# Group-normalised multi-head attention with LoRA weights and relative position terms

A Trainium2 kernel in raw Bass, and a series of changes to it. Each change is traced through the code, then its result is given.

`prepare` merges the LoRA factors into the weights and splits the weights into fp16 high and low parts; `attend` then runs 32 pairs of images through group normalisation, Q, K and V products, scores with relative-position terms, softmax, the product with V and the output projection. Each engine walks its own order list through `sequence`, so steps of neighbouring pairs are interleaved in rounds. Matrix products land in a PSUM `ring` of five banks whose reuse is computed by `ring_plan`, while the scores and the attention output have their own banks. Probabilities and values are split into fp16 high and low parts, padded with zeros, and transposed by DMA from the SP queue before the product with V. Everything across engines is ordered by counting semaphores, and the Pool engine zeroes the padded buffers at the start.

## The inputs

The reference program's inputs, by name, type and shape:

~~~text
x: float32 [64, 14, 14, 768]
L0_conv_qkv_w: float32 [2304, 768]
L0_conv_qkv_b: float32 [2304]
L0_conv_proj_w: float32 [768, 768]
L0_conv_proj_b: float32 [768]
L0_conv_la_q: float32 [4, 768]
L0_conv_lb_q: float32 [768, 4]
L0_conv_la_v: float32 [4, 768]
L0_conv_lb_v: float32 [768, 4]
L0_conv_rel_pos_h: float32 [27, 64]
L0_conv_rel_pos_w: float32 [27, 64]
~~~

## The kernel

This version passes the check below. Parts that the changes do not touch are left out, as marked.

~~~python
from contextlib import ExitStack
import concourse.bass as bass
from concourse import mybir
F32 = mybir.dt.float32
F16 = mybir.dt.float16
U32 = mybir.dt.uint32
ALU = mybir.AluOpType
ACT = mybir.ActivationFunctionType
AX = mybir.AxisListType
RMAX = bass.bass_isa.ReduceOp.max
B, H, W, C = 64, 14, 14, 768
NH, HD = 12, 64
LORA = 4
GROUPS = 32
EPS = 1e-5
PAIRS = B // 2
TOK = H * W
HALF = TOK // 2
ROWS = 112
KEYS = 128
BANKS = 5
NT = 2 * TOK
CT = C // 128
HP = NH // 2
GP = C // GROUPS
SW = H * 2 * HP
RC = 3
RCH = (H + RC - 1) // RC
YS = 2
HEADS_A = 5
REL_ONE = 4096.0
REL_EXP = float(8.0 / REL_ONE)
SCALE = HD ** -0.5
def each(kind, old, *ks):
    return [(kind, old, k) for k in ks]
PE_ORDER = (
# ... lines 37 to 47 left out
    + each("S", 0, 11) + each("P", 0, 9) + each("K", -1, 0) + each("Y", 1, 5) + each("Z", 1, 4))
def soft(u):
    return each("N", 0, u) + each("T", 0, u)
ACT_ORDER = (
    each("Y", 2, 5) + each("U", -1, 1) + soft(0) + each("V", 0, 0)
    + each("K", 0, 1) + each("P", 1, 11) + soft(1) + each("V", 0, 1)
    + each("Y", 1, 0) + each("I", -1, 0) + each("N", 0, 2) + each("K", 0, 2) + each("T", 0, 2) + each("I", -1, 1)
    + each("Y", 1, 1) + each("P", 0, 1) + soft(3) + each("Y", 1, 2)
    + each("V", 0, 2) + soft(4) + each("K", 0, 3)
    + each("Q", -1, 0) + each("P", 0, 3) + soft(5) + each("V", 0, 3) + each("LD", -2, 0)
    + each("Q", -1, 1) + each("N", 0, 6) + each("K", 0, 4) + each("T", 0, 6)
    + each("Q", -1, 2) + each("P", 0, 5) + soft(7) + each("V", 0, 4)
    + each("Q", -1, 3) + soft(8) + each("Q", -1, 4)
    + each("Q", -1, 5) + each("P", 0, 7) + each("N", 0, 9) + each("K", 0, 5) + each("T", 0, 9) + each("R", -1, 0)
    + each("Y", 1, 3)
    + each("R", -1, 1, 2) + each("N", 0, 10) + each("R", -1, 3, 4) + each("T", 0, 10) + each("V", 0, 5)
    + each("Y", 1, 4) + each("U", -2, 0) + each("P", 0, 9) + each("N", 0, 11) + each("K", -1, 0) + each("T", 0, 11))
DVE_ORDER = (
    each("S", 0, 0) + each("Z", 2, 4) + soft(0) + each("V", 0, 0) + each("Z", 2, 5) + each("D", -1, 1)
    + each("S", 0, 1) + each("G", -1, 1) + each("K", 0, 1) + each("P", 1, 11) + each("E", -1, 0) + soft(1)
    + each("G", -1, 2) + each("V", 0, 1) + each("H", -1, 0)
    + each("S", 0, 2) + each("H", -1, 1) + each("N", 0, 2) + each("K", 0, 2) + each("T", 0, 2) + each("L", -1, 0)
    + each("S", 0, 3) + each("Z", 1, 0) + each("P", 0, 1) + each("L", -1, 1) + soft(3)
    + each("S", 0, 4) + each("V", 0, 2) + each("Z", 1, 1) + soft(4) + each("K", 0, 3)
    + each("S", 0, 5) + each("Z", 1, 2) + each("Q", -1, 0) + each("P", 0, 3) + soft(5) + each("V", 0, 3)
    + each("S", 0, 6) + each("Q", -1, 1) + each("N", 0, 6) + each("K", 0, 4) + each("T", 0, 6) + each("A", -2, 0)
    + each("S", 0, 7) + each("Q", -1, 2) + each("P", 0, 5) + soft(7) + each("V", 0, 4) + each("A", -2, 1)
    + each("S", 0, 8) + each("Q", -1, 3) + each("G", -2, 0) + soft(8) + each("Q", -1, 4) + each("B", -2, 0)
    + each("S", 0, 9) + each("Q", -1, 5) + each("P", 0, 7) + each("N", 0, 9) + each("K", 0, 5) + each("T", 0, 9)
    + each("R", -1, 0)
    + each("S", 0, 10) + each("R", -1, 1, 2) + each("N", 0, 10) + each("R", -1, 3, 4) + each("T", 0, 10) + each("V", 0, 5)
    + each("S", 0, 11) + each("Z", 1, 3) + each("P", 0, 9) + each("N", 0, 11) + each("K", -1, 0) + each("T", 0, 11)
    + each("B", -2, 1) + each("D", -2, 0))
POOL_ORDER = each("G", -1, 1)
SP_ORDER = (
# ... lines 83 to 94 left out
PER_PAIR = {"Q": 6, "K": 6, "V": 6, "R": RCH, "Y": 6, "Z": 6, "G": 3}
def sequence(order, pairs):
    return [(kind, q - old, k) for q in range(-2, pairs + 2) for kind, old, k in order if 0 <= q - old < pairs]
def ring_plan(pairs):
    users = [step for step in sequence(PE_ORDER, pairs) if step[0] in PER_PAIR]
    bank = {step: n % BANKS for n, step in enumerate(users)}
    user_before = {step: users[n - BANKS] for n, step in enumerate(users) if n >= BANKS}
    return bank, user_before
def wait(eng, sem, count):
    if count > 0:
        eng.wait_ge(sem, count)
def build(nc, x, qkv_w, qkv_b, proj_w, proj_b, la_q, lb_q, la_v, lb_v, rel_h, rel_w, out, pairs=PAIRS):
    V, A, T, G = nc.vector, nc.scalar, nc.tensor, nc.gpsimd
    with ExitStack() as keep:
        def sb(stack, name, shape, dt):
            return stack.enter_context(nc.sbuf_tensor(name, shape, dt))
# ... lines 111 to 126 left out
        x_in = keep.enter_context(nc.semaphore("x_in"))
# ... lines 128 to 131 left out
def prepare(nc, g):
# ... lines 133 to 135 left out
    NR = 2 * H - 1
    with ExitStack() as own:
# ... lines 138 to 151 left out
        ring = own.enter_context(nc.psum_tensor("prep_ring", [128, 4, 512], F32))
        lora_ps = own.enter_context(nc.psum_tensor("lora_ps", [128, 4, 512], F32))
        sem = lambda name: own.enter_context(nc.semaphore(name))
# ... lines 155 to 167 left out
        def _(sp):
            sp.dma_start(la[:, 0, :], g["la_q"]).then_inc(lora_in, 16)
            sp.dma_start(la[:, 1, :], g["la_v"]).then_inc(lora_in, 16)
            sp.dma_start(lb[:, 0], g["lb_q"].rearrange("(p j) r -> p j r", j=CT)).then_inc(lora_in, 16)
            sp.dma_start(lb[:, 1], g["lb_v"].rearrange("(p j) r -> p j r", j=CT)).then_inc(lora_in, 16)
            for i, src in ((0, g["qkv_w"][0:C]), (1, g["qkv_w"][C:2 * C]), (2, g["qkv_w"][2 * C:3 * C]),
                           (3, g["proj_w"])):
                sp.dma_start(stage[:, CT * i:CT * i + CT, :],
                             src.rearrange("(j p) c -> p j c", p=128)).then_inc(w_in[i], 16)
            sp.dma_start(g["x_sb"][:, :, :], g["x_rows"][0]).then_inc(g["x_in"], 16)
        @block.scalar
        def _(act):
            act.dma_start(bias[:, 0:18], g["qkv_b"].rearrange("(j p) -> p j", p=128),
                          allow_slow_non_contiguous=True).then_inc(small_in, 16)
            act.dma_start(bias[:, 18:24], g["proj_b"].rearrange("(j p) -> p j", p=128),
                          allow_slow_non_contiguous=True).then_inc(small_in, 16)
            for copy in range(2):
                act.dma_start(rel[:, 0, copy, :], g["rel_h"]).then_inc(small_in, 16)
                act.dma_start(rel[:, 1, copy, :], g["rel_w"]).then_inc(small_in, 16)
            act.wait_ge(scaled, 1)
            for n, (grp, t, j0) in enumerate(turns):
                act.wait_ge(turned, n + 1)
                A.activation(w_hi[:, t, 128 * j0:128 * j0 + 384], ring[:, n % 4, 0:384], ACT.Copy,
                             scale=inv[:, grp:grp + 1]).then_inc(hi_made, 1)
            act.wait_ge(rel_ps_done, 1)
            for ax in range(2):
                A.activation(rel16[:, 0, ax, :], lora_ps[:, ax, 0:TOK], ACT.Copy,
                             scale=inv[:, 4:5]).then_inc(rel_hi_made, 1)
        @block.gpsimd
        def _(pool):
            count = [0]
            def step(ins):
                count[0] += 1
                ins.then_inc(pool_step, 1)
                pool.wait_ge(pool_step, count[0])
            step(G.memset(ident[:, :], 0.0))
            step(G.affine_select(out=ident[:, :], in_=ident[:, :], compare_op=ALU.not_equal, fill=1.0, base=0,
                                 pattern=[[-1, 128]], channel_multiplier=1))
            step(G.memset(gmean[:, :], 1.0 / (GP * TOK)))
            step(G.memset(pick[:, :, :], 0.0))
            step(G.affine_select(out=pick[:, :, :], in_=pick[:, :, :], compare_op=ALU.not_equal, fill=1.0,
                                 base=1 - H, pattern=[[-1, H], [1, H]], channel_multiplier=1))
            step(G.memset(onehot[:, :], 0.0))
            for quad in range(4):
                view = onehot[:, :].rearrange("p (h w) -> p h w", h=H)
                pattern = [[-1, H], [0, W]] if quad % 2 == 0 else [[0, H], [-1, W]]
                for part in range(2):
                    step(G.affine_select(out=view, in_=view, compare_op=ALU.not_equal, fill=REL_ONE,
                                         base=-(32 * quad + 16 * part), pattern=pattern, channel_multiplier=1))
            step(G.memset(mask[:, :], 0.0))
            for at in range(16, 128, 16):
                step(G.affine_select(out=mask[:, :], in_=mask[:, :], compare_op=ALU.is_ge,
                                     fill=float(at // 16 % 2), base=at - 1, pattern=[[0, 1]],
                                     channel_multiplier=-1))
            G.memset(mx[:, :], 0.0).then_inc(consts_made, 1)
            pool.wait_ge(maxima, 1)
            G.partition_all_reduce(top[:, :], mx[:, :], 128, RMAX).then_inc(reduced, 1)
        @block.vector
        def _(dve):
            count = [0]
            def step(ins):
                count[0] += 1
                ins.then_inc(dve_step, 1)
                dve.wait_ge(dve_step, count[0])
# ... lines 232 to 235 left out
            def maximum(i):
                V.tensor_reduce(mx[:, i:i + 1], stage[:, CT * i:CT * i + CT, :], AX.XY, ALU.max,
                                apply_absolute_value=True)
# ... lines 239 to 266 left out
            step(V.tensor_tensor(mx[:, 0:3], mx[:, 0:3], bmx[:, 0:3], ALU.max))
            V.tensor_scalar(mx[:, :], mx[:, :], 1e-30, None, ALU.max).then_inc(maxima, 1)
            dve.wait_ge(reduced, 1)
            step(V.tensor_tensor(pw[:, :].bitcast(U32), top[:, :].bitcast(U32), expo[:, :], ALU.bitwise_and))
# ... lines 271 to 282 left out
            for n, (grp, t, j0) in enumerate(turns):
                dve.wait_ge(hi_made, n + 1)
                V.scalar_tensor_tensor(w_lo[:, t, 128 * j0:128 * j0 + 384], ring[:, n % 4, 0:384],
                                       inv[:, grp:grp + 1], w_hi[:, t, 128 * j0:128 * j0 + 384],
                                       ALU.mult, ALU.subtract).then_inc(lo_made, 1)
            for ax in range(2):
                dve.wait_ge(rel_hi_made, ax + 1)
                V.scalar_tensor_tensor(rel16[:, 1, ax, :], lora_ps[:, ax, 0:TOK], inv[:, 4:5],
                                       rel16[:, 0, ax, :], ALU.mult, ALU.subtract).then_inc(rel_lo_made, 1)
            dve.wait_ge(rel_lo_made, 2)
            for part, table in enumerate((rt_hi, rt_lo)):
# ... lines 294 to 298 left out
        @block.tensor
        def _(pe):
            pe.wait_ge(lora_in, 16 * 4)
            pe.wait_ge(pool_step, 2)
            for which in range(2):
                for j in range(CT):
                    last = T.transpose(ring[0:LORA, 2 * which + j // 4, 128 * (j % 4):128 * (j % 4) + 128],
                                       lb[:, which, j, :], ident[:, :])
            last.then_inc(lb_turned, 1)
            pe.wait_ge(lbT_made, 4)
            for n, j in enumerate(lora_tiles):
                if n >= 2:
                    pe.wait_ge(merged, n - 1)
                which, jj = n // CT, n % CT
                for half in range(2):
                    last = T.matmul(lora_ps[:, 2 * (n % 2) + half, 0:384],
                                    lbT[:, which, 128 * jj:128 * jj + 128],
                                    la[:, which, 384 * half:384 * half + 384], start=True, stop=True)
                last.then_inc(lora_done, 1)
            pe.wait_ge(merged, 12)
            pe.wait_ge(small_in, 16 * 6)
            pe.wait_ge(pool_step, 5)
            for ax in range(2):
                last = T.matmul(lora_ps[:, ax, 0:TOK], rel[:, ax, :, :].rearrange("r c d -> r (c d)"),
                                pick[:, :, :].rearrange("r a b -> r (a b)"), start=True, stop=True)
            last.then_inc(rel_ps_done, 1)
            pe.wait_ge(w_in[1], 16)
            pe.wait_ge(w_in[3], 16)
            for n, (grp, t, j0) in enumerate(turns):
                if n >= 4:
                    pe.wait_ge(lo_made, n - 3)
                for i in range(3):
                    last = T.transpose(ring[:, n % 4, 128 * i:128 * i + 128],
                                       stage[:, j0 + i, 128 * t:128 * t + 128], ident[:, :])
                last.then_inc(turned, 1)
def attend(nc, g, pairs):
# ... lines 335 to 342 left out
    with ExitStack() as own:
        S = lambda name, shape, dt: sb(own, name, shape, dt)
        sem = lambda name: own.enter_context(nc.semaphore(name))
# ... lines 346 to 351 left out
        qw_hi, qw_lo = columns[:, 0], columns[:, 1]
        squares = xs[0:HALF].rearrange("p a b c -> p (a b c)").bitcast(F32).rearrange("p (b c) -> p b c", b=4)
        k_hi = S("k_hi", [128, 2, NT], F16)
        k_lo = S("k_lo", [128, 2, NT], F16)
        rel_sb = S("rel_sb", [128, HP, NT], F16)
        rel_q = S("rel_q", [128, HP, NT], F16)
        rel_part = S("rel_part", [128, 2, RC * SW], F16)
        v_split = S("v_split", [128, 2, 2, 4, KEYS], F16)
        v_tok = S("v_tok", [128, 2, 2, 4, 128], F16)
        prob = S("prob", [HALF, 2, 2, TOK], F32)
        split = S("split", [ROWS, 2, 2, 2, 2, 2, KEYS], F16)
        turned = S("turned", [128, 2, 2, 2, 2, 2, ROWS], F16)
        o_hi = S("o_hi", [128, 2, HP, NT], F16)
        o_lo = S("o_lo", [128, 2, HP, NT], F16)
# ... lines 366 to 369 left out
        row_sum = S("row_sum", [HALF, 2, 4], F32)
        row_inv = S("row_inv", [HALF, 2, 4], F32)
        sums = S("sums", [HALF, 2, GROUPS], F32)
        mean = S("mean", [HALF, 2, GROUPS], F32)
# ... lines 374 to 377 left out
        diagonal = S("diagonal", [2 * GROUPS, 2 * GROUPS], F32)
        ones = S("ones", [2 * GROUPS, HALF], F32)
        ring = own.enter_context(nc.psum_tensor("ring", [128, BANKS, 512], F32))
        score = own.enter_context(nc.psum_tensor("score", [128, 2, 512], F32))
        o_ps = own.enter_context(nc.psum_tensor("o_ps", [128, 512], F32))
        y_in = [sem(f"y_in{i}") for i in range(YS)]
        y_out = [sem(f"y_out{i}") for i in range(YS)]
        rel_copied_a, rel_copied_b = sem("rel_copied_a"), sem("rel_copied_b")
        done = {k: sem(f"done_{k}") for k in PER_PAIR}
        read = {k: sem(f"read_{k}") for k in PER_PAIR}
        hi_made = {k: sem(f"hi_made_{k}") for k in ("Q", "K", "V", "R")}
        scores_done, neg_max_made, exps_done = sem("scores_done"), sem("neg_max_made"), sem("exps_done")
        head0_hi_made, head1_hi_made, split_made = sem("head0_hi_made"), sem("head1_hi_made"), sem("split_made")
        pads_zeroed, sp_go = sem("pads_zeroed"), sem("sp_go")
        v_in = [sem("v_in0"), sem("v_in1")]
        turned_in = [sem("turned_in0"), sem("turned_in1")]
        pv_done, o_hi_made, o_lo_made = sem("pv_done"), sem("o_hi_made"), sem("o_lo_made")
        row_max_made, row_inv_made = sem("row_max_made"), sem("row_inv_made")
        minus_half_made = sem("minus_half_made")
        summed, centred, squared = sem("summed"), sem("centred"), sem("squared")
        inv_dev_made, diagonal_made = sem("inv_dev_made"), sem("diagonal_made")
        normed, xs_hi_made, xs_lo_made, xn_in = sem("normed"), sem("xs_hi_made"), sem("xs_lo_made"), sem("xn_in")
        bank_of, user_before = ring_plan(pairs)
        block = own.enter_context(nc.Block())
        @block.sync
        def _(sp):
            def copy_rel(heads, copied):
                for head in range(2):
                    for ax in range(2):
                        at = 64 * head + 32 * ax
                        sp.dma_start(rel_q[at:at + 32, heads],
                                     rel_sb[64 * ax + 32 * head:64 * ax + 32 * head + 32, heads]).then_inc(copied, 16)
            for kind, p, k in sequence(SP_ORDER, pairs):
                if kind == "CA":
                    wait(sp, read["R"], RCH * p + RCH)
                    wait(sp, scores_done, 12 * (p - 1) + 2 * HEADS_A)
                    copy_rel(slice(0, HEADS_A), rel_copied_a)
                elif kind == "CB":
                    wait(sp, read["R"], RCH * p + RCH)
                    wait(sp, scores_done, 12 * p)
                    copy_rel(slice(HEADS_A, HP), rel_copied_b)
                elif kind == "VT":
                    wait(sp, read["V"], 6 * p + k + 1)
                    sp.sem_inc(sp_go, 1)
                    if 12 * p + 2 * k - 2 > 0:
                        wait(sp, pv_done, 12 * p + 2 * k - 2)
                        sp.sem_inc(sp_go, 1)
                    sp.dma_start_transpose(v_tok[:, k % 2].rearrange("p a b d -> p (a b) d"),
                                           v_split[:, k % 2].rearrange("d a b k -> d (a b k)")).then_inc(v_in[k % 2], 16)
                elif kind == "T":
                    wait(sp, split_made, 12 * p + k + 1)
                    sp.sem_inc(sp_go, 1)
                    sp.dma_start_transpose(turned[:, k % 2].rearrange("p a b c d r -> p (a b c d) r"),
                                           split[:, k % 2].rearrange("r a b c d k -> r (a b c d k)")
                                           ).then_inc(turned_in[k % 2], 16)
                elif kind == "XT":
                    part, image = k // 2, k % 2
                    wait(sp, xs_lo_made if part else xs_hi_made, 2 * p + image + 1)
                    sp.sem_inc(sp_go, 1)
                    sp.dma_start_transpose(xn[:, p % 2, part, 2 * image:2 * image + 2].rearrange("p b c r -> p (b c) r"),
                                           xs[0:ROWS, part, 2 * image:2 * image + 2].rearrange("r b c -> r (b c)")
                                           ).then_inc(xn_in, 16)
                elif kind == "ST":
                    wait(sp, read["Z"], 6 * p + k + 1)
                    sp.dma_start(out_rows[p][:, :, 128 * k:128 * k + 128], y_sb[:, k % YS]).then_inc(y_out[k % YS], 16)
                elif kind == "LY":
                    wait(sp, y_out[k % YS], 16 * (CT // YS) * p + 16 * (k // YS))
                    sp.dma_start(y_sb[:, k % YS], x_rows[p][:, :, 128 * k:128 * k + 128]).then_inc(y_in[k % YS], 16)
            for slot in range(YS):
                sp.wait_ge(y_out[slot], 16 * (CT // YS) * pairs)
        @block.tensor
        def _(pe):
            for step in sequence(PE_ORDER, pairs):
                kind, p, k = step
                par = p % 2
                if kind in PER_PAIR:
                    bank = bank_of[step]
                    if step in user_before:
                        before, p_before, k_before = user_before[step]
                        wait(pe, read[before], PER_PAIR[before] * p_before + k_before + 1)
                if kind in ("Q", "K", "V"):
                    j = CT * "QKV".index(kind) + k
                    for c in range(CT):
                        if kind == "Q" and k == 0 and c == 0:
                            wait(pe, xn_in, 64 * p + 64)
                        for part, (w, xx) in enumerate(((w_hi, 0), (w_hi, 1), (w_lo, 0))):
                            last = T.matmul(ring[:, bank, 0:NT], w[:, c, 128 * j:128 * j + 128],
# ... lines 465 to 467 left out
                elif kind == "R":
                    if k == 0:
                        wait(pe, read["Q"], 6 * p + 6)
                    T.matmul(ring[:, bank, 0:2], w_hi[:, 0, 0:128], w_hi[:, 0, 0:2], start=True, stop=True)
                    n_rows = min(RC, H - RC * k)
# ... lines 473 to 488 left out
                elif kind == "S":
                    hp, image = k // 2, k % 2
                    if k == 0:
                        wait(pe, rel_copied_a, 64 * p + 64)
                    if k == 2 * HEADS_A:
                        wait(pe, rel_copied_b, 64 * p + 64)
                    wait(pe, read["K"], 6 * p + hp + 1)
                    wait(pe, exps_done, 12 * p + k)
                    c0 = TOK * image
                    keys = slice(c0, c0 + TOK)
                    for half in range(2):
                        qs = slice(c0 + HALF * half, c0 + HALF * half + HALF)
                        to = slice(TOK * half, TOK * half + TOK)
                        for part, (stat, kk) in enumerate((
                                (q_hi[:, par, hp], k_hi[:, hp % 2, keys]), (q_lo[:, par, hp], k_hi[:, hp % 2, keys]),
                                (q_hi[:, par, hp], k_lo[:, hp % 2, keys]), (rel_q[:, hp], onehot))):
                            for head in range(2):
                                rows = slice(64 * head, 64 * head + 64)
                                last = T.matmul(score[0:HALF, head, to], stat[rows, qs], kk[rows, :],
                                                start=(part == 0), stop=(part == 3))
                    last.then_inc(scores_done, 1)
                elif kind == "P":
                    hp, image = k // 2, k % 2
                    wait(pe, turned_in[image], 96 * p + 16 * hp + 16)
                    wait(pe, v_in[hp % 2], 48 * p + 16 * (hp // 2) + 16)
                    if image == 0:
                        wait(pe, o_lo_made, 6 * p + hp)
                    c0 = TOK * image
                    for kh in range(2):
                        for part, (vv, pp) in enumerate(((0, 0), (0, 1), (1, 0))):
                            for head in range(2):
                                rows = slice(64 * head, 64 * head + 64)
                                last = T.matmul(o_ps[rows, c0:c0 + TOK], v_tok[0:HALF, hp % 2, vv, 2 * image + kh, rows],
                                                turned[0:HALF, image, pp, head, :, kh, 0:HALF],
                                                start=(kh == 0 and part == 0), stop=(kh == 1 and part == 2))
                    last.then_inc(pv_done, 1)
                elif kind == "Y":
                    if k == 0:
                        wait(pe, o_lo_made, 6 * p + 6)
                    j = 3 * CT + k
                    for c in range(HP):
                        for part, (w, oo) in enumerate(((w_hi, o_hi), (w_hi, o_lo), (w_lo, o_hi))):
                            last = T.matmul(ring[:, bank, 0:NT], w[:, c, 128 * j:128 * j + 128], oo[:, par, c, :],
                                            start=(c == 0 and part == 0), stop=(c == HP - 1 and part == 2))
                    last.then_inc(done[kind], 1)
                elif kind == "Z":
                    wait(pe, read["Y"], 6 * p + k + 1)
                    for i in range(4):
                        last = T.transpose(ring[0:HALF, bank, 128 * i:128 * i + 128],
                                           yT[:, HALF * i:HALF * i + HALF], ident[:, :])
                    last.then_inc(done[kind], 1)
                elif kind == "G":
                    if k < 2:
                        wait(pe, summed, 4 * p + 2 * k + 2)
                    else:
                        wait(pe, diagonal_made, p + 1)
                    both = sums[:, :, :].rearrange("p n g -> p (n g)")
                    if k == 0:
                        last = T.matmul(ring[0:HALF, bank, 0:2 * GROUPS], gmean[:, :], both, start=True, stop=True)
                    elif k == 1:
                        last = T.matmul(ring[0:2 * GROUPS, bank, 0:1], both, gmean[:, 0:1], start=True, stop=True)
                    else:
                        last = T.matmul(ring[0:HALF, bank, 0:2 * GROUPS], ones[:, :], diagonal[:, :], start=True, stop=True)
                    last.then_inc(done[kind], 1)
        @block.scalar
        def _(act):
            act.wait_ge(pads_zeroed, 4)
            for step in sequence(ACT_ORDER, pairs):
                kind, p, k = step
                par = p % 2
                bank = bank_of[step] if kind in PER_PAIR else 0
                if kind == "LD":
                    if p > 0:
                        wait(act, xs_lo_made, 2 * p)
                        act.dma_start(x_sb[:, :, :], x_rows[p]).then_inc(x_in, 16)
                elif kind in ("Q", "K"):
                    wait(act, done[kind], 6 * p + k + 1)
                    j = CT * "QK".index(kind) + k
                    to = q_hi[:, par, k, :] if kind == "Q" else k_hi[:, k % 2, :]
                    last = A.activation(to, ring[:, bank, 0:NT], ACT.Identity, bias=bias[:, j:j + 1])
                    if kind == "Q":
                        by_column = ring[:, bank, 0:NT].rearrange("p (a w) -> p w a", w=W)
                        last = A.activation(qw_hi[:, k], by_column, ACT.Identity, bias=bias[:, j:j + 1])
                    last.then_inc(hi_made[kind], 1)
                elif kind == "V":
                    wait(act, done[kind], 6 * p + k + 1)
                    A.activation(v_split[:, k % 2, 0, :, 0:HALF],
                                 ring[:, bank, 0:NT].rearrange("p (a k) -> p a k", a=4),
                                 ACT.Copy).then_inc(hi_made[kind], 1)
                elif kind == "R":
                    wait(act, done[kind], RCH * p + k + 1)
                    wait(act, read["R"], RCH * p + k - 1)
                    n_rows = min(RC, H - RC * k)
                    n = SW * n_rows
                    A.activation(rel_part[0:64, k % 2, 0:n], ring[0:64, bank, 0:n], ACT.Copy,
                                 scale=rel_hi_scale[0:64, :])
                    A.activation(rel_part[64:128, k % 2, 0:n],
                                 ring[64:128, bank, 0:n].rearrange("p (i x) -> p x i", i=n_rows), ACT.Copy,
                                 scale=rel_hi_scale[64:128, :]).then_inc(hi_made[kind], 1)
                elif kind == "N":
                    wait(act, neg_max_made, 12 * p + k + 1)
                    for i in range(4):
                        head, half = i // 2, i % 2
                        last = A.activation(prob[:, head, half, :], score[0:HALF, head, TOK * half:TOK * half + TOK],
                                            ACT.Exp, bias=neg_max[:, k % 2, i:i + 1], scale=exp_scale[0:HALF, :],
                                            accum_out=row_sum[:, k % 2, i:i + 1])
                    last.then_inc(exps_done, 1)
                elif kind == "T":
                    wait(act, row_inv_made, 12 * p + k + 1)
                    wait(act, pv_done, 12 * p + k - 1)
                    for half in range(2):
                        last = A.activation(split[0:HALF, k % 2, 0, 0, half, :, 0:HALF],
                                            prob[:, 0, half, :].rearrange("p (a k) -> p a k", a=2),
                                            ACT.Copy, scale=row_inv[:, k % 2, half:half + 1])
                    last.then_inc(head0_hi_made, 1)
                elif kind == "P":
                    hp = k // 2
                    wait(act, pv_done, 12 * p + k + 1)
                    A.activation(o_hi[:, par, hp, :], o_ps[:, 0:NT], ACT.Identity,
                                 bias=bias[:, 2 * CT + hp:2 * CT + hp + 1]).then_inc(o_hi_made, 1)
                elif kind == "Y":
                    wait(act, done[kind], 6 * p + k + 1)
                    wait(act, done["Z"], 6 * p + k)
                    A.activation(yT[:, :], ring[:, bank, 0:NT], ACT.Identity,
                                 bias=bias[:, 3 * CT + k:3 * CT + k + 1],
                                 scale=y_scale[:, :]).then_inc(read["Y"], 1)
                elif kind == "U":
                    wait(act, centred, 2 * p + k + 1)
                    wait(act, done["R"], RCH * p)
                    two = slice(2 * k, 2 * k + 2)
                    A.activation(squares[:, two], x_sb[:, two, :], ACT.Square).then_inc(squared, 1)
                elif kind == "I":
                    wait(act, normed, 2 * p + k + 1)
                    two = slice(2 * k, 2 * k + 2)
                    A.activation(xs[0:HALF, 0, two], x_sb[:, two, :], ACT.Copy).then_inc(xs_hi_made, 1)
        @block.gpsimd
        def _(pool):
            G.memset(split[:, :, :, :, :, :, :].rearrange("r s a b c d k -> r (s a b c d k)"), 0.0).then_inc(pads_zeroed, 1)
            G.memset(v_split[:, :, :, :, :].rearrange("p s a b k -> p (s a b k)"), 0.0).then_inc(pads_zeroed, 1)
            G.memset(xs[:, :, :, :].rearrange("p a b c -> p (a b c)"), 0.0).then_inc(pads_zeroed, 1)
            G.memset(ones[:, :], 1.0).then_inc(pads_zeroed, 1)
            G.memset(minus_half[:, :], -0.5).then_inc(minus_half_made, 1)
            pool.wait_ge(minus_half_made, 1)
            for kind, p, k in sequence(POOL_ORDER, pairs):
                wait(pool, read["G"], 3 * p + 2)
                G.tensor_tensor(inv_dev[:, :], var_eps[:, :], minus_half[:, :], ALU.pow).then_inc(inv_dev_made, 1)
        @block.vector
        def _(dve):
            dve.wait_ge(pads_zeroed, 4)
            for step in sequence(DVE_ORDER, pairs):
                kind, p, k = step
                par = p % 2
                bank = bank_of[step] if kind in PER_PAIR else 0
                if kind in ("Q", "K"):
                    wait(dve, hi_made[kind], 6 * p + k + 1)
                    j = CT * "QK".index(kind) + k
                    hi, lo = ((q_hi[:, par, k, :], q_lo[:, par, k, :]) if kind == "Q"
                              else (k_hi[:, k % 2, :], k_lo[:, k % 2, :]))
                    last = V.scalar_tensor_tensor(lo, ring[:, bank, 0:NT], bias[:, j:j + 1], hi, ALU.add, ALU.subtract)
                    if kind == "Q":
                        by_column = ring[:, bank, 0:NT].rearrange("p (a w) -> p w a", w=W)
# ... lines 650 to 652 left out
                elif kind == "V":
                    wait(dve, hi_made[kind], 6 * p + k + 1)
                    V.tensor_tensor(v_split[:, k % 2, 1, :, 0:HALF],
                                    ring[:, bank, 0:NT].rearrange("p (a k) -> p a k", a=4),
                                    v_split[:, k % 2, 0, :, 0:HALF], ALU.subtract).then_inc(read[kind], 1)
                elif kind == "R":
                    if k == 0:
# ... lines 660 to 666 left out
                    V.scalar_tensor_tensor(to.rearrange("p g i w -> p g (i w)"),
                                           ring[0:64, bank, 0:n].rearrange("p (g w) -> p g w", w=wide),
                                           rel_scale[0:64, :],
                                           rel_part[0:64, k % 2, 0:n].rearrange("p (g w) -> p g w", w=wide),
                                           ALU.mult, ALU.subtract)
                    to = rel_sb[64:128, :, :].rearrange("p a (b h w) -> p (a b h) w", b=2, h=H)[:, :, lines]
                    last = V.scalar_tensor_tensor(to, ring[64:128, bank, 0:n].rearrange("p (i x) -> p x i", i=n_rows),
                                                  rel_scale[64:128, :],
                                                  rel_part[64:128, k % 2, 0:n].rearrange("p (x i) -> p x i", i=n_rows),
                                                  ALU.mult, ALU.subtract)
                    last.then_inc(read[kind], 1)
                elif kind == "S":
                    wait(dve, scores_done, 12 * p + k + 1)
                    V.tensor_reduce(row_max[:, k % 2, :],
                                    score[0:HALF, :, 0:2 * TOK].rearrange("p a (b k) -> p a b k", b=2),
                                    AX.X, ALU.max).then_inc(row_max_made, 1)
                    wait(dve, row_max_made, 12 * p + k + 1)
                    V.tensor_scalar(neg_max[:, k % 2, :], row_max[:, k % 2, :], neg_scale[0:HALF, :], None,
                                    ALU.mult).then_inc(neg_max_made, 1)
                elif kind == "N":
                    wait(dve, exps_done, 12 * p + k + 1)
                    V.reciprocal(row_inv[:, k % 2, :], row_sum[:, k % 2, :]).then_inc(row_inv_made, 1)
                    wait(dve, row_inv_made, 12 * p + k + 1)
                    wait(dve, turned_in[k % 2], 96 * p + 16 * (k // 2))
                    for half in range(2):
                        last = V.tensor_scalar(split[0:HALF, k % 2, 0, 1, half, :, 0:HALF],
                                               prob[:, 1, half, :].rearrange("p (a k) -> p a k", a=2),
                                               row_inv[:, k % 2, 2 + half:3 + half], None, ALU.mult)
                    last.then_inc(head1_hi_made, 1)
                elif kind == "T":
                    for head in (1, 0):
                        wait(dve, head1_hi_made if head else head0_hi_made, 12 * p + k + 1)
                        for half in range(2):
                            last = V.scalar_tensor_tensor(
                                split[0:HALF, k % 2, 1, head, half, :, 0:HALF],
                                prob[:, head, half, :].rearrange("p (a k) -> p a k", a=2),
                                row_inv[:, k % 2, 2 * head + half:2 * head + half + 1],
                                split[0:HALF, k % 2, 0, head, half, :, 0:HALF], ALU.mult, ALU.subtract)
                    last.then_inc(split_made, 1)
                elif kind == "P":
                    hp = k // 2
                    wait(dve, o_hi_made, 6 * p + hp + 1)
                    V.scalar_tensor_tensor(o_lo[:, par, hp, :], o_ps[:, 0:NT], bias[:, 2 * CT + hp:2 * CT + hp + 1],
# ... lines 710 to 721 left out
                elif kind == "D":
                    wait(dve, squared, 2 * p + k + 1)
                    two = slice(2 * k, 2 * k + 2)
                    V.tensor_reduce(sums[:, k, :], squares[:, two].rearrange("p b (g c) -> p g b c", c=GP),
                                    AX.XY, ALU.add).then_inc(summed, 1)
                elif kind == "G" and k == 1:
                    wait(dve, done["G"], 3 * p + 2)
                    V.tensor_scalar(var_eps[:, :], ring[0:2 * GROUPS, bank, 0:1], EPS, None,
                                    ALU.add).then_inc(read["G"], 1)
                elif kind == "E":
                    wait(dve, inv_dev_made, p + 1)
                    V.tensor_scalar(diagonal[:, :], ident[0:2 * GROUPS, 0:2 * GROUPS], inv_dev[:, :], None,
                                    ALU.mult).then_inc(diagonal_made, 1)
                elif kind == "G":
                    wait(dve, done["G"], 3 * p + k + 1)
# ... lines 737 to 751 left out
_INS = ["x", "L0_conv_qkv_w", "L0_conv_qkv_b", "L0_conv_proj_w", "L0_conv_proj_b", "L0_conv_la_q",
        "L0_conv_lb_q", "L0_conv_la_v", "L0_conv_lb_v", "L0_conv_rel_pos_h", "L0_conv_rel_pos_w"]
def kernel(**inputs):
# ... lines 755 to 759 left out
    for name in _INS:
        a = np.ascontiguousarray(inputs[name])
        arrays[f"in_{name}"] = a
        args.append(nc.dram_tensor(f"in_{name}", a.shape, mybir.dt.from_np(a.dtype), kind="ExternalInput").ap())
    args.append(nc.dram_tensor("out_0", (B, H, W, C), F32, kind="ExternalOutput").ap())
# ... lines 765 to 768 left out
~~~

## The check

Each version is built for the chip and then run in the instruction-level simulator with its race detector on. The run must end, and the outputs must be finite and agree with the reference within bounds. A version can fail by a data race (a PSUM bank conflict among them), a semaphore race, a deadlock, NaN or inf, wrong values, a read of memory that it has not written, or a refusal by the build. The simulator fills memory that was never written with NaN and refuses most reads of bytes that still belong to an earlier tile.

## Change 1, to the kernel above

~~~diff
--- before.py
+++ after.py
@@ -63,7 +63,7 @@
     + each("R", -1, 1, 2) + each("N", 0, 10) + each("R", -1, 3, 4) + each("T", 0, 10) + each("V", 0, 5)
     + each("Y", 1, 4) + each("U", -2, 0) + each("P", 0, 9) + each("N", 0, 11) + each("K", -1, 0) + each("T", 0, 11))
 DVE_ORDER = (
-    each("S", 0, 0) + each("Z", 2, 4) + soft(0) + each("V", 0, 0) + each("Z", 2, 5) + each("D", -1, 1)
+    each("S", 0, 0) + each("D", -1, 1) + soft(0) + each("V", 0, 0) + each("Z", 2, 4, 5)
     + each("S", 0, 1) + each("G", -1, 1) + each("K", 0, 1) + each("P", 1, 11) + each("E", -1, 0) + soft(1)
     + each("G", -1, 2) + each("V", 0, 1) + each("H", -1, 0)
     + each("S", 0, 2) + each("H", -1, 1) + each("N", 0, 2) + each("K", 0, 2) + each("T", 0, 2) + each("L", -1, 0)
@@ -388,7 +388,8 @@
         hi_made = {k: sem(f"hi_made_{k}") for k in ("Q", "K", "V", "R")}
         scores_done, neg_max_made, exps_done = sem("scores_done"), sem("neg_max_made"), sem("exps_done")
         head0_hi_made, head1_hi_made, split_made = sem("head0_hi_made"), sem("head1_hi_made"), sem("split_made")
-        pads_zeroed, sp_go = sem("pads_zeroed"), sem("sp_go")
+        xs_zeroed, v_zeroed, split_zeroed, ones_made = sem("xs_zeroed"), sem("v_zeroed"), sem("split_zeroed"), sem("ones_made")
+        sp_go = sem("sp_go")
         v_in = [sem("v_in0"), sem("v_in1")]
         turned_in = [sem("turned_in0"), sem("turned_in1")]
         pv_done, o_hi_made, o_lo_made = sem("pv_done"), sem("o_hi_made"), sem("o_lo_made")
@@ -541,6 +542,8 @@
                     if k < 2:
                         wait(pe, summed, 4 * p + 2 * k + 2)
                     else:
+                        if p == 0:
+                            pe.wait_ge(ones_made, 1)
                         wait(pe, diagonal_made, p + 1)
                     both = sums[:, :, :].rearrange("p n g -> p (n g)")
                     if k == 0:
@@ -552,7 +555,6 @@
                     last.then_inc(done[kind], 1)
         @block.scalar
         def _(act):
-            act.wait_ge(pads_zeroed, 4)
             for step in sequence(ACT_ORDER, pairs):
                 kind, p, k = step
                 par = p % 2
@@ -572,6 +574,8 @@
                     last.then_inc(hi_made[kind], 1)
                 elif kind == "V":
                     wait(act, done[kind], 6 * p + k + 1)
+                    if p == 0 and k == 0:
+                        act.wait_ge(v_zeroed, 1)
                     A.activation(v_split[:, k % 2, 0, :, 0:HALF],
                                  ring[:, bank, 0:NT].rearrange("p (a k) -> p a k", a=4),
                                  ACT.Copy).then_inc(hi_made[kind], 1)
@@ -595,12 +599,15 @@
                     last.then_inc(exps_done, 1)
                 elif kind == "T":
                     wait(act, row_inv_made, 12 * p + k + 1)
+                    if p == 0 and k == 0:
+                        act.wait_ge(split_zeroed, 1)
                     wait(act, pv_done, 12 * p + k - 1)
-                    for half in range(2):
-                        last = A.activation(split[0:HALF, k % 2, 0, 0, half, :, 0:HALF],
-                                            prob[:, 0, half, :].rearrange("p (a k) -> p a k", a=2),
-                                            ACT.Copy, scale=row_inv[:, k % 2, half:half + 1])
-                    last.then_inc(head0_hi_made, 1)
+                    for head, made in enumerate((head0_hi_made, head1_hi_made)):
+                        for half in range(2):
+                            last = A.activation(split[0:HALF, k % 2, 0, head, half, :, 0:HALF],
+                                                prob[:, head, half, :].rearrange("p (a k) -> p a k", a=2),
+                                                ACT.Copy, scale=row_inv[:, k % 2, 2 * head + half:2 * head + half + 1])
+                        last.then_inc(made, 1)
                 elif kind == "P":
                     hp = k // 2
                     wait(act, pv_done, 12 * p + k + 1)
@@ -623,18 +630,17 @@
                     A.activation(xs[0:HALF, 0, two], x_sb[:, two, :], ACT.Copy).then_inc(xs_hi_made, 1)
         @block.gpsimd
         def _(pool):
-            G.memset(split[:, :, :, :, :, :, :].rearrange("r s a b c d k -> r (s a b c d k)"), 0.0).then_inc(pads_zeroed, 1)
-            G.memset(v_split[:, :, :, :, :].rearrange("p s a b k -> p (s a b k)"), 0.0).then_inc(pads_zeroed, 1)
-            G.memset(xs[:, :, :, :].rearrange("p a b c -> p (a b c)"), 0.0).then_inc(pads_zeroed, 1)
-            G.memset(ones[:, :], 1.0).then_inc(pads_zeroed, 1)
             G.memset(minus_half[:, :], -0.5).then_inc(minus_half_made, 1)
+            G.memset(ones[:, :], 1.0).then_inc(ones_made, 1)
+            G.memset(xs[:, :, :, :].rearrange("p a b c -> p (a b c)"), 0.0).then_inc(xs_zeroed, 1)
+            G.memset(v_split[:, :, :, :, :].rearrange("p s a b k -> p (s a b k)"), 0.0).then_inc(v_zeroed, 1)
+            G.memset(split[:, :, :, :, :, :, :].rearrange("r s a b c d k -> r (s a b c d k)"), 0.0).then_inc(split_zeroed, 1)
             pool.wait_ge(minus_half_made, 1)
             for kind, p, k in sequence(POOL_ORDER, pairs):
                 wait(pool, read["G"], 3 * p + 2)
                 G.tensor_tensor(inv_dev[:, :], var_eps[:, :], minus_half[:, :], ALU.pow).then_inc(inv_dev_made, 1)
         @block.vector
         def _(dve):
-            dve.wait_ge(pads_zeroed, 4)
             for step in sequence(DVE_ORDER, pairs):
                 kind, p, k = step
                 par = p % 2
@@ -687,14 +693,11 @@
                     wait(dve, exps_done, 12 * p + k + 1)
                     V.reciprocal(row_inv[:, k % 2, :], row_sum[:, k % 2, :]).then_inc(row_inv_made, 1)
                     wait(dve, row_inv_made, 12 * p + k + 1)
+                    if p == 0 and k == 0:
+                        dve.wait_ge(split_zeroed, 1)
                     wait(dve, turned_in[k % 2], 96 * p + 16 * (k // 2))
-                    for half in range(2):
-                        last = V.tensor_scalar(split[0:HALF, k % 2, 0, 1, half, :, 0:HALF],
-                                               prob[:, 1, half, :].rearrange("p (a k) -> p a k", a=2),
-                                               row_inv[:, k % 2, 2 + half:3 + half], None, ALU.mult)
-                    last.then_inc(head1_hi_made, 1)
                 elif kind == "T":
-                    for head in (1, 0):
+                    for head in (0, 1):
                         wait(dve, head1_hi_made if head else head0_hi_made, 12 * p + k + 1)
                         for half in range(2):
                             last = V.scalar_tensor_tensor(
~~~

The change replaces `pads_zeroed` with one semaphore per memset, reorders those memsets and `DVE_ORDER`, and moves the second head's high half in `split` from the Vector to the Scalar engine. Two things are to be checked: whether the Scalar engine's writes to `split` follow the transpose that last read that slot, and whether the memset of `xs` is ordered before the first write through `squares`.

Slot `k % 2` of `split` was last read by the transpose of step k-2. `P` of k-2 waits for `turned_in[image]` at 96p + 16(hp-1) + 16 = 96p + 16hp, all sixteen increments of that transpose, and its last matmul brings `pv_done` to 12p + k - 1. The Scalar engine's `wait(act, pv_done, 12 * p + k - 1)` stands before the loop over both heads, so both heads' writes follow the read.

The `xs` memset writes the whole of `xs` and raises `xs_zeroed`. `squares` is a view of rows 0 to 97 of the same bytes. With `each("U", -2, 0)`, round -2 gives pair 0, and `LD` does nothing there because of `if p > 0`, so `U` is the Scalar engine's first instruction in `attend`. The line `act.wait_ge(pads_zeroed, 4)` is gone. `U` waits on `centred` at 1, which no memset raises, and on `done["R"]` at 0, which `wait` skips. The Scalar waits on `v_zeroed` and `split_zeroed` belong to round 0. Memset and `U` write the same bytes unordered, and a late memset erases the squares that `D` sums.

Verdict: it fails with a data race.

Result: the version failed with a data race.

~~~text
RaceCondition: Single-core race (core 0)
WRITE(xs) without proper synchronization with prior op WRITE(xs) which is Pool instruction #33, but this WRITE is only synchronized with Pool instructions through #30.
Prior Instruction I-46293 :  PL Memset out=[dt.float16@xs_set:[[6144, 128], [1, 6144]]] mode=Const constant=0  update:S[xs_zeroed]++1
Current Instruction I-38745 : ACT Activation wait:S[centred]>=1 out=[dt.float32@xs_set:[[3072, 98], [1, 1536]]] in=[dt.float32@x_sb_set:[[3072, 98], [1, 1536]], 0, 1, 0] func=ActivationFunctionType.Square  update:S[squared]++1
~~~

## Change 2, to the kernel above

~~~diff
--- before.py
+++ after.py
@@ -63,7 +63,7 @@
     + each("R", -1, 1, 2) + each("N", 0, 10) + each("R", -1, 3, 4) + each("T", 0, 10) + each("V", 0, 5)
     + each("Y", 1, 4) + each("U", -2, 0) + each("P", 0, 9) + each("N", 0, 11) + each("K", -1, 0) + each("T", 0, 11))
 DVE_ORDER = (
-    each("S", 0, 0) + each("Z", 2, 4) + soft(0) + each("V", 0, 0) + each("Z", 2, 5) + each("D", -1, 1)
+    each("S", 0, 0) + each("D", -1, 1) + soft(0) + each("V", 0, 0) + each("Z", 2, 4, 5)
     + each("S", 0, 1) + each("G", -1, 1) + each("K", 0, 1) + each("P", 1, 11) + each("E", -1, 0) + soft(1)
     + each("G", -1, 2) + each("V", 0, 1) + each("H", -1, 0)
     + each("S", 0, 2) + each("H", -1, 1) + each("N", 0, 2) + each("K", 0, 2) + each("T", 0, 2) + each("L", -1, 0)
@@ -388,7 +388,8 @@
         hi_made = {k: sem(f"hi_made_{k}") for k in ("Q", "K", "V", "R")}
         scores_done, neg_max_made, exps_done = sem("scores_done"), sem("neg_max_made"), sem("exps_done")
         head0_hi_made, head1_hi_made, split_made = sem("head0_hi_made"), sem("head1_hi_made"), sem("split_made")
-        pads_zeroed, sp_go = sem("pads_zeroed"), sem("sp_go")
+        xs_zeroed, v_zeroed, split_zeroed, ones_made = sem("xs_zeroed"), sem("v_zeroed"), sem("split_zeroed"), sem("ones_made")
+        sp_go = sem("sp_go")
         v_in = [sem("v_in0"), sem("v_in1")]
         turned_in = [sem("turned_in0"), sem("turned_in1")]
         pv_done, o_hi_made, o_lo_made = sem("pv_done"), sem("o_hi_made"), sem("o_lo_made")
@@ -541,6 +542,8 @@
                     if k < 2:
                         wait(pe, summed, 4 * p + 2 * k + 2)
                     else:
+                        if p == 0:
+                            pe.wait_ge(ones_made, 1)
                         wait(pe, diagonal_made, p + 1)
                     both = sums[:, :, :].rearrange("p n g -> p (n g)")
                     if k == 0:
@@ -552,7 +555,6 @@
                     last.then_inc(done[kind], 1)
         @block.scalar
         def _(act):
-            act.wait_ge(pads_zeroed, 4)
             for step in sequence(ACT_ORDER, pairs):
                 kind, p, k = step
                 par = p % 2
@@ -572,6 +574,8 @@
                     last.then_inc(hi_made[kind], 1)
                 elif kind == "V":
                     wait(act, done[kind], 6 * p + k + 1)
+                    if p == 0 and k == 0:
+                        act.wait_ge(v_zeroed, 1)
                     A.activation(v_split[:, k % 2, 0, :, 0:HALF],
                                  ring[:, bank, 0:NT].rearrange("p (a k) -> p a k", a=4),
                                  ACT.Copy).then_inc(hi_made[kind], 1)
@@ -595,6 +599,8 @@
                     last.then_inc(exps_done, 1)
                 elif kind == "T":
                     wait(act, row_inv_made, 12 * p + k + 1)
+                    if p == 0 and k == 0:
+                        act.wait_ge(split_zeroed, 1)
                     wait(act, pv_done, 12 * p + k - 1)
                     for half in range(2):
                         last = A.activation(split[0:HALF, k % 2, 0, 0, half, :, 0:HALF],
@@ -623,18 +629,17 @@
                     A.activation(xs[0:HALF, 0, two], x_sb[:, two, :], ACT.Copy).then_inc(xs_hi_made, 1)
         @block.gpsimd
         def _(pool):
-            G.memset(split[:, :, :, :, :, :, :].rearrange("r s a b c d k -> r (s a b c d k)"), 0.0).then_inc(pads_zeroed, 1)
-            G.memset(v_split[:, :, :, :, :].rearrange("p s a b k -> p (s a b k)"), 0.0).then_inc(pads_zeroed, 1)
-            G.memset(xs[:, :, :, :].rearrange("p a b c -> p (a b c)"), 0.0).then_inc(pads_zeroed, 1)
-            G.memset(ones[:, :], 1.0).then_inc(pads_zeroed, 1)
             G.memset(minus_half[:, :], -0.5).then_inc(minus_half_made, 1)
+            G.memset(ones[:, :], 1.0).then_inc(ones_made, 1)
+            G.memset(xs[:, :, :, :].rearrange("p a b c -> p (a b c)"), 0.0).then_inc(xs_zeroed, 1)
+            G.memset(v_split[:, :, :, :, :].rearrange("p s a b k -> p (s a b k)"), 0.0).then_inc(v_zeroed, 1)
+            G.memset(split[:, :, :, :, :, :, :].rearrange("r s a b c d k -> r (s a b c d k)"), 0.0).then_inc(split_zeroed, 1)
             pool.wait_ge(minus_half_made, 1)
             for kind, p, k in sequence(POOL_ORDER, pairs):
                 wait(pool, read["G"], 3 * p + 2)
                 G.tensor_tensor(inv_dev[:, :], var_eps[:, :], minus_half[:, :], ALU.pow).then_inc(inv_dev_made, 1)
         @block.vector
         def _(dve):
-            dve.wait_ge(pads_zeroed, 4)
             for step in sequence(DVE_ORDER, pairs):
                 kind, p, k = step
                 par = p % 2
@@ -687,6 +692,8 @@
                     wait(dve, exps_done, 12 * p + k + 1)
                     V.reciprocal(row_inv[:, k % 2, :], row_sum[:, k % 2, :]).then_inc(row_inv_made, 1)
                     wait(dve, row_inv_made, 12 * p + k + 1)
+                    if p == 0 and k == 0:
+                        dve.wait_ge(split_zeroed, 1)
                     wait(dve, turned_in[k % 2], 96 * p + 16 * (k // 2))
                     for half in range(2):
                         last = V.tensor_scalar(split[0:HALF, k % 2, 0, 1, half, :, 0:HALF],
~~~

The change replaces the shared `pads_zeroed` with one semaphore per memset, reorders the memsets, moves the waits to individual steps, and places `D` before the `Z` steps in `DVE_ORDER`. Two things are to be checked: whether the memset of `xs` completes before any engine writes those bytes, `squares` included, and whether the `ring` banks held by the `Z` steps are released without a circular wait.

`squares` is `xs[0:HALF]` seen as fp32, so `U` with `k == 0` writes 1536 fp32 values, half of the row, on partitions 0 to 97. The Pool memset covers the whole of `xs` and stands third in its queue, behind `minus_half` and `ones`. In round -2, `each("U", -2, 0)` yields pair 0 and is the Scalar engine's first instruction in `attend`, since `LD` is skipped for p = 0. Its waits are `centred` at 1 and `done["R"]` at 0, the second being dropped by `if count > 0`. No memset raises `centred`. The block's opening wait on `pads_zeroed` is deleted, and the Scalar engine's new waits, on `v_zeroed` and `split_zeroed`, come in round 0. Nothing makes `U` follow the memset, although the memset raises `xs_zeroed`: the two writes to `xs` race, and zeros can replace squares.

At the banks, `D`, `N`, `T` and `V` now precede the `Z` steps. They wait on `squared`, `exps_done`, `row_inv_made`, `split_zeroed`, `turned_in`, the head semaphores and `hi_made["V"]`. The Scalar step `Y` waits for `done["Z"]`, which PE raises, not for `read["Z"]`. None of these waits names `read["Z"]`; which PE step takes a `Z` bank next is decided in lines of `PE_ORDER` that are left out.

Verdict: it fails with a data race.

Result: the version failed with a data race.

~~~text
RaceCondition: Single-core race (core 0)
WRITE(xs) without proper synchronization with prior op WRITE(xs) which is Pool instruction #33, but this WRITE is only synchronized with Pool instructions through #30.
Prior Instruction I-45525 :  PL Memset out=[dt.float16@xs_set:[[6144, 128], [1, 6144]]] mode=Const constant=0  update:S[xs_zeroed]++1
Current Instruction I-38745 : ACT Activation wait:S[centred]>=1 out=[dt.float32@xs_set:[[3072, 98], [1, 1536]]] in=[dt.float32@x_sb_set:[[3072, 98], [1, 1536]], 0, 1, 0] func=ActivationFunctionType.Square  update:S[squared]++1
~~~

## Change 3, to the kernel above

This one passes the check and is taken as given; later changes start from it.

~~~diff
--- before.py
+++ after.py
@@ -388,7 +388,8 @@
         hi_made = {k: sem(f"hi_made_{k}") for k in ("Q", "K", "V", "R")}
         scores_done, neg_max_made, exps_done = sem("scores_done"), sem("neg_max_made"), sem("exps_done")
         head0_hi_made, head1_hi_made, split_made = sem("head0_hi_made"), sem("head1_hi_made"), sem("split_made")
-        pads_zeroed, sp_go = sem("pads_zeroed"), sem("sp_go")
+        xs_zeroed, v_zeroed, split_zeroed, ones_made = sem("xs_zeroed"), sem("v_zeroed"), sem("split_zeroed"), sem("ones_made")
+        sp_go = sem("sp_go")
         v_in = [sem("v_in0"), sem("v_in1")]
         turned_in = [sem("turned_in0"), sem("turned_in1")]
         pv_done, o_hi_made, o_lo_made = sem("pv_done"), sem("o_hi_made"), sem("o_lo_made")
@@ -541,6 +542,8 @@
                     if k < 2:
                         wait(pe, summed, 4 * p + 2 * k + 2)
                     else:
+                        if p == 0:
+                            pe.wait_ge(ones_made, 1)
                         wait(pe, diagonal_made, p + 1)
                     both = sums[:, :, :].rearrange("p n g -> p (n g)")
                     if k == 0:
@@ -552,7 +555,6 @@
                     last.then_inc(done[kind], 1)
         @block.scalar
         def _(act):
-            act.wait_ge(pads_zeroed, 4)
             for step in sequence(ACT_ORDER, pairs):
                 kind, p, k = step
                 par = p % 2
@@ -572,6 +574,8 @@
                     last.then_inc(hi_made[kind], 1)
                 elif kind == "V":
                     wait(act, done[kind], 6 * p + k + 1)
+                    if p == 0 and k == 0:
+                        act.wait_ge(v_zeroed, 1)
                     A.activation(v_split[:, k % 2, 0, :, 0:HALF],
                                  ring[:, bank, 0:NT].rearrange("p (a k) -> p a k", a=4),
                                  ACT.Copy).then_inc(hi_made[kind], 1)
@@ -595,6 +599,8 @@
                     last.then_inc(exps_done, 1)
                 elif kind == "T":
                     wait(act, row_inv_made, 12 * p + k + 1)
+                    if p == 0 and k == 0:
+                        act.wait_ge(split_zeroed, 1)
                     wait(act, pv_done, 12 * p + k - 1)
                     for half in range(2):
                         last = A.activation(split[0:HALF, k % 2, 0, 0, half, :, 0:HALF],
@@ -614,6 +620,8 @@
                                  scale=y_scale[:, :]).then_inc(read["Y"], 1)
                 elif kind == "U":
                     wait(act, centred, 2 * p + k + 1)
+                    if p == 0 and k == 0:
+                        act.wait_ge(xs_zeroed, 1)
                     wait(act, done["R"], RCH * p)
                     two = slice(2 * k, 2 * k + 2)
                     A.activation(squares[:, two], x_sb[:, two, :], ACT.Square).then_inc(squared, 1)
@@ -623,18 +631,17 @@
                     A.activation(xs[0:HALF, 0, two], x_sb[:, two, :], ACT.Copy).then_inc(xs_hi_made, 1)
         @block.gpsimd
         def _(pool):
-            G.memset(split[:, :, :, :, :, :, :].rearrange("r s a b c d k -> r (s a b c d k)"), 0.0).then_inc(pads_zeroed, 1)
-            G.memset(v_split[:, :, :, :, :].rearrange("p s a b k -> p (s a b k)"), 0.0).then_inc(pads_zeroed, 1)
-            G.memset(xs[:, :, :, :].rearrange("p a b c -> p (a b c)"), 0.0).then_inc(pads_zeroed, 1)
-            G.memset(ones[:, :], 1.0).then_inc(pads_zeroed, 1)
             G.memset(minus_half[:, :], -0.5).then_inc(minus_half_made, 1)
+            G.memset(ones[:, :], 1.0).then_inc(ones_made, 1)
+            G.memset(xs[:, :, :, :].rearrange("p a b c -> p (a b c)"), 0.0).then_inc(xs_zeroed, 1)
+            G.memset(v_split[:, :, :, :, :].rearrange("p s a b k -> p (s a b k)"), 0.0).then_inc(v_zeroed, 1)
+            G.memset(split[:, :, :, :, :, :, :].rearrange("r s a b c d k -> r (s a b c d k)"), 0.0).then_inc(split_zeroed, 1)
             pool.wait_ge(minus_half_made, 1)
             for kind, p, k in sequence(POOL_ORDER, pairs):
                 wait(pool, read["G"], 3 * p + 2)
                 G.tensor_tensor(inv_dev[:, :], var_eps[:, :], minus_half[:, :], ALU.pow).then_inc(inv_dev_made, 1)
         @block.vector
         def _(dve):
-            dve.wait_ge(pads_zeroed, 4)
             for step in sequence(DVE_ORDER, pairs):
                 kind, p, k = step
                 par = p % 2
@@ -687,6 +694,8 @@
                     wait(dve, exps_done, 12 * p + k + 1)
                     V.reciprocal(row_inv[:, k % 2, :], row_sum[:, k % 2, :]).then_inc(row_inv_made, 1)
                     wait(dve, row_inv_made, 12 * p + k + 1)
+                    if p == 0 and k == 0:
+                        dve.wait_ge(split_zeroed, 1)
                     wait(dve, turned_in[k % 2], 96 * p + 16 * (k // 2))
                     for half in range(2):
                         last = V.tensor_scalar(split[0:HALF, k % 2, 0, 1, half, :, 0:HALF],
~~~

## Change 4, on top of change 3

~~~diff
--- before.py
+++ after.py
@@ -602,11 +602,12 @@
                     if p == 0 and k == 0:
                         act.wait_ge(split_zeroed, 1)
                     wait(act, pv_done, 12 * p + k - 1)
-                    for half in range(2):
-                        last = A.activation(split[0:HALF, k % 2, 0, 0, half, :, 0:HALF],
-                                            prob[:, 0, half, :].rearrange("p (a k) -> p a k", a=2),
-                                            ACT.Copy, scale=row_inv[:, k % 2, half:half + 1])
-                    last.then_inc(head0_hi_made, 1)
+                    for head, made in enumerate((head0_hi_made, head1_hi_made)):
+                        for half in range(2):
+                            last = A.activation(split[0:HALF, k % 2, 0, head, half, :, 0:HALF],
+                                                prob[:, head, half, :].rearrange("p (a k) -> p a k", a=2),
+                                                ACT.Copy, scale=row_inv[:, k % 2, 2 * head + half:2 * head + half + 1])
+                        last.then_inc(made, 1)
                 elif kind == "P":
                     hp = k // 2
                     wait(act, pv_done, 12 * p + k + 1)
@@ -697,13 +698,8 @@
                     if p == 0 and k == 0:
                         dve.wait_ge(split_zeroed, 1)
                     wait(dve, turned_in[k % 2], 96 * p + 16 * (k // 2))
-                    for half in range(2):
-                        last = V.tensor_scalar(split[0:HALF, k % 2, 0, 1, half, :, 0:HALF],
-                                               prob[:, 1, half, :].rearrange("p (a k) -> p a k", a=2),
-                                               row_inv[:, k % 2, 2 + half:3 + half], None, ALU.mult)
-                    last.then_inc(head1_hi_made, 1)
                 elif kind == "T":
-                    for head in (1, 0):
+                    for head in (0, 1):
                         wait(dve, head1_hi_made if head else head0_hi_made, 12 * p + k + 1)
                         for half in range(2):
                             last = V.scalar_tensor_tensor(
~~~

The change moves the second head's high-half write into `split` from the Vector engine's `N` step to the Scalar engine's `T` step, and the Vector engine's `T` step now takes head 0 first. Two things are to be checked: whether `pv_done` orders the Scalar engine's head-1 write after the transpose reading that slot, and whether `prob` stays intact until both engines have read both heads.

The transpose that last read slot `k % 2` of `split` belongs to step k-2. Each slot has six transposes per pair at 16 increments, 96 in all. `P` of k-2 waits for `turned_in[image]` at 96p + 16hp, which includes all of that transpose, and its last matmul makes `pv_done` 12p + k - 1. That is the count in `wait(act, pv_done, 12 * p + k - 1)`, placed before the loop over both heads. For k = 0 and 1 of a later pair it names the previous pair's steps 10 and 11; in pair 0 these are first uses, behind `split_zeroed`. The head-1 write is ordered.

`prob` has no slot index, so `N` of k+1 overwrites what step k reads. The Scalar `T` raises `head0_hi_made` and `head1_hi_made` once each, after its reads of each head. The Vector `T` waits for each at 12p + k + 1 before it reads that head itself. `DVE_ORDER` lists `S` of k+1 after it, on a queue that the Trainium skill's PSUM page calls strict FIFO, and the Scalar `N` of k+1 waits for that step's `neg_max_made`. All reads of `prob` precede its overwrite.

Verdict: it passes the check.

Result: the version passed the check.
